# A change to a kernel

A Trainium2 kernel in raw Bass. Each change is traced through the code before it is run; then its result is given, and at the end why.

## The inputs

From the reference program:

~~~python
kernel_name = 'mk_xattn_ffn_d1_seqx_r4_11aa29'
~~~

The reference program's inputs, by name, type and shape:

~~~text
x: float32 [8, 512, 256]
ctx_2048: float32 [8, 512, 512]
mask_BxS2_fk1: float32 [8, 512]
L0_xattn_W_src: float32 [512, 512]
L0_xattn_b_src: float32 [512]
L0_xattn_W_tgt: float32 [256, 256]
L0_xattn_b_tgt: float32 [256]
L0_xattn_W_out: float32 [256, 512]
L0_xattn_b_out: float32 [256]
L0_ffn_gate_w: float32 [16, 256]
L0_ffn_w_gate: float32 [16, 256, 128]
L0_ffn_w_up: float32 [16, 256, 128]
L0_ffn_w_down: float32 [16, 128, 256]
L0_ffn_sw_gate: float32 [256, 128]
L0_ffn_sw_up: float32 [256, 128]
L0_ffn_sw_down: float32 [128, 256]
~~~

## The kernel

This version passes the check below. Parts that the changes do not touch are left out, as marked.

~~~python
from collections import Counter
from contextlib import ExitStack
import concourse.bass as bass
from concourse import mybir
F32 = mybir.dt.float32
F32R = mybir.dt.float32r
I32 = mybir.dt.int32
ALU = mybir.AluOpType
ACT = mybir.ActivationFunctionType
AX = mybir.AxisListType
B, S, D, F = 8, 512, 256, 512
HEADS, HD = 8, 32
E, H = 16, 128
NG = 2 * B
NU = 8 * NG
LN_EPS = 1e-5
# ... lines 17 to 23 stand in the diff
LAG = 2
NH = LAG + 1
N_LN1, N_LN2, N_GROWS, N_GATE = 24, 28, 18, 14
TODO = [(b, e) for b in range(B) for e in range(E + 1)]
def order():
    def chain(name, count, *key):
        return [(name, *key, i) for i in range(count)]
    out = []
    def run(c, k=None):
        k = len(c) if k is None else min(k, len(c))
        out.extend(c[:k])
        del c[:k]
    def pieces(g):
        if g >= NG:
            return []
        b, j = divmod(g, 2)
        own = [(0, [("q", g)]), (0.5, [("cut_q", g)]), (1.25, [("k", g)]),
               (1.5, [("cut_k", g), ("bias_row", g), ("stack", g, 0), ("stack", g, 1)] if g < 2 else
                [("cut_k", g), ("stack", g, 0), ("stack", g, 1)]),
               (3.5, [("stack", g, 2)]),
               (5.5, [("stack", g, 3)] if g < 2 else [("bias_row", g), ("stack", g, 3)]),
               (3, [("y", b, 0, j)]), (2, [("v", b, j)])]
        if j == 0:
            return [(0, [("mask_bias", b)]), *own]
        own.append((7.75, [("load_x", b + 2), ("load_mask", b + 2)] if b + 2 < B else []))
        if b + 1 < B:
            own += [((4.75, 5, 5.5, 6, 6.5, 7.5)[k], ahead(b + 1, k)) for k in range(6)]
        return own
    def ahead(b, part):
        if part >= 4:
            return [("turn_x", b, part - 4)]
# ... lines 55 to 60 stand in the diff
    run(ln, 8)
    out.append(("wt_hi",))
    out.extend(("ctx", 0, k) for k in range(4))
    out.append(("ws_hi",))
# ... lines 65 to 71 stand in the diff
    out += [("k", 0), ("cut_k", 0), ("bias_row", 0), *[("stack", 0, h) for h in range(4)]]
# ... lines 73 to 79 stand in the diff
        out.append(("scores", n))
    out += [("k", 1), ("cut_q", 1), ("cut_k", 1), ("load_mask", 2), ("bias_row", 1), ("stack", 1, 0), ("stack", 1, 1),
            *both_max(0, 3, range(4)), ("shift", 0, 1), ("stack", 1, 2), ("stack", 1, 3)]
    for k in range(6):
# ... lines 84 to 90 stand in the diff
        if g + 1 < NG:
            when = [(t, n // 2, n % 2) for n, t in enumerate((0, 0.5, 1, 1.5, 2.5, 3.5, 4.5, 5.5))]
            if g == 0:
                when = [(min(t + 1, 7), h, p) for t, h, p in when]
            for at, h, p in when:
                slots[at] += both_max(g + 1, h, (2 * p, 2 * p + 1))
            slots[2.5 if g else 3.5].append(("shift", g + 1, 0))
            slots[7.5].append(("shift", g + 1, 1))
        if g + 2 < NG:
# ... lines 100 to 109 stand in the diff
            slots[6].append(("early_w", 1))
            for n in range(3, 8):
                slots[n + 0.75] += norm[:7]
                del norm[:7]
        if g == NG - 1:
            slots[0].append(("early_w", 2))
            slots[1].append(("turn_x2", 0, 0))
            slots[2].append(("turn_x2", 0, 1))
            slots[3].append(("early_w", 3))
            slots[4].append(("early_w", 4))
            slots[5.75] += gating[:1]
# ... lines 121 to 143 stand in the diff
    def load_c(upto):
        nonlocal cb
        while cb < min(upto, B * E) and cb // E in turned:
            out.append(("load_c", cb))
# ... lines 148 to 188 left out
COUNT = {}
_seen = Counter()
for _step in ORDER:
# ... lines 192 to 199 stand in the diff
BANK_BEFORE = dict(zip(RING3[3:], RING3)) | dict(zip(RING2[2:], RING2))
class Waiter:
    def __init__(self, engine):
        self.engine, self.passed = engine, {}
    def wait_ge(self, sem, value):
        if self.passed.get(sem.name, 0) < value:
            self.passed[sem.name] = value
            self.engine.wait_ge(sem, value)
def hi3(ah, al, bh, bl):
    return [(ah, bh), (ah, bl), (al, bh)]
def f32(ap):
    return ap.bitcast(F32)
def build(nc, x, ctxT, mask, WsT, bs_k, bs_v, WtT, bt, WoT, bo, gate, wg, wu, wd, ident, out):
    cscr = nc.dram_tensor("combine_scratch", (B, E, S), F32, kind="Internal").ap()
    with ExitStack() as top:
        made = {}
        def sem(name):
            if name not in made:
                made[name] = top.enter_context(nc.semaphore(name))
            return made[name]
        P = [top.enter_context(nc.psum_tensor(f"ps{i}", [128, 512], F32)) for i in range(4)]
        STP = [top.enter_context(nc.psum_tensor(f"pst{i}", [128, 2, 512], F32)) for i in range(2)]
        GP = [P[0][:, :], P[1][:, :], STP[1][:, 0, :], STP[1][:, 1, :]]
        YP = STP[0]
        at_first_end = ORDER.index(("first_ends",))
        early_steps = set(ORDER[:at_first_end])
        def bank(step):
            return P[BANK[step] + (0 if step in early_steps else 2)][:, :]
# ... lines 228 to 230 left out
        ID = sb("ident_sb", [128, 128])
# ... lines 232 to 236 left out
        s1 = maker(p1)
        early_at = -(-nc.sbuf_base // 32) * 32
        CR = s1("ctx_raw", [128, 4, S])
        CH, CL = s1("ctx_h", [128, 4, S], F32R), s1("ctx_l", [128, 4, S], F32R)
        WSh, WSl = s1("wsrc_h", [128, 4, 512], F32R), s1("wsrc_l", [128, 4, 512], F32R)
        WTh, WTl = s1("wtgt_h", [128, 2, D], F32R), s1("wtgt_l", [128, 2, D], F32R)
        FB = s1("f_buf", [128, 2, S])
        PH = {n: s1(f"{n}_h", [128, S], F32R) for n in "qk"}
        PL = {n: s1(f"{n}_l", [128, S], F32R) for n in "qk"}
# ... lines 246 to 273 stand in the diff
            size = 4
            for n in shape[1:]:
# ... lines 276 to 290 left out
        HHB, HLB = s2("hh", [128, NH, S], F32R), s2("hl", [128, NH, S], F32R)
# ... lines 292 to 294 left out
        DNh, DNl = (WX[:, :, 1024 + D * n:1024 + D * n + D] for n in range(2))
        def count(*step):
            return COUNT[step]
        def bank_free(step):
            s = BANK_BEFORE.get(step)
# ... lines 300 to 307 stand in the diff
                return sem("y_add"), COUNT[s]
            if kind == "max":
                return sem("max"), COUNT[s]
            if kind == "shift":
# ... lines 312 to 321 stand in the diff
                return sem("x2_lo"), COUNT[s]
            if kind == "gating":
                return sem("gating"), N_GATE * s[1] + 1
            if kind == "turn_c":
                return sem("ct"), COUNT[s]
            return sem("o_add"), COUNT[s]
        def stacked(g, h):
# ... lines 329 to 334 stand in the diff
            return sem(f"ld_mask{b % 2}"), 16 * (b // 2 + 1)
        def row_loaded(g):
            return sem(f"bias_row{g % 2}"), 16 * (g // 2 + 1)
# ... lines 338 to 345 left out
        SMALL = 16 * 5
# ... lines 347 to 352 left out
        def load_mask(e, b):
# ... lines 354 to 357 left out
        def rows(ap, n):
            return ap.rearrange("(a n) -> a n", a=1).to_broadcast([128, n])
        def sync_program(engine):
            sp = Waiter(engine)
# ... lines 362 to 367 left out
            for step in ORDER:
                kind = step[0]
                if kind == "first_loads":
                    load_x(engine, 0)
                    engine.dma_start(ID[:, :], ident).then_inc(sem("ld_ident"), 16)
                    engine.dma_start(ws_raw[0], WsT[0:256, :].rearrange("(k p) o -> p k o", p=128)).then_inc(
                        sem("ld_ws0"), 16)
# ... lines 375 to 381 stand in the diff
                    load_mask(engine, 1)
                    engine.dma_start(wo_raw, WoT.rearrange("(k p) o -> p k o", p=128)).then_inc(sem("ld_wo"), 16)
                elif kind == "load_x":
                    if step[1] == 2:
                        sp.wait_ge(sem("ln1"), LN1)
# ... lines 387 to 393 stand in the diff
                    sp.wait_ge(sem("ctx_lo"), 4 * b)
                    load_ctx(engine, b)
                elif kind == "bias_row":
                    g = step[1]
                    sp.wait_ge(sem("ones"), 3)
                    sp.wait_ge(sem("mask_bias"), g // 2 + 1)
# ... lines 400 to 403 left out
                elif kind == "stack":
                    _, g, h = step
                    z, r = g % 2, slice(32 * h, 32 * h + 32)
                    n = sem(f"stack{z}{h}")
                    sp.wait_ge(sem("q_lo"), g + 1)
                    sp.wait_ge(sem("k_lo"), g + 1)
# ... lines 410 to 415 left out
                elif kind == "shift":
                    _, g, a = step
                    sp.wait_ge(sem("nm"), COUNT[step])
# ... lines 419 to 423 left out
                    sp.wait_ge(sem("q_lo"), NG)
                    sp.wait_ge(sem("k_lo"), NG)
                    sp.wait_ge(sem("v_f"), 2 * B)
                    sp.wait_ge(sem("k"), NG)
                    sp.wait_ge(sem("y_add"), COUNT["y", B - 1, 0, 1])
                    sp.wait_ge(sem("x_bo"), B)
                    sp.wait_ge(sem("mask_bias"), B)
# ... lines 431 to 442 left out
                    sp.wait_ge(sem("ct"), b + 1)
# ... lines 444 to 460 left out
        def tensor_program(engine):
# ... lines 462 to 467 left out
            def turns(parts, done):
                for n, (dst, src) in enumerate(parts):
                    k = src.shape[0]
                    ins = engine.transpose(dst, src, ID[0:k, 0:k])
                ins.then_inc(done, 1)
            def own_bank(step):
                free = bank_free(step)
                if free is not None:
                    pe.wait_ge(*free)
                return bank(step)
            pe.wait_ge(sem("ld_ident"), 16)
            for step in ORDER:
# ... lines 480 to 482 left out
                    pe.wait_ge(sem("ln1"), LN1 * (b + 1))
# ... lines 484 to 490 left out
                    pe.wait_ge(sem("wt_lo"), 1)
# ... lines 492 to 499 left out
                    pe.wait_ge(sem("ws_lo"), 2)
# ... lines 501 to 506 left out
                    pe.wait_ge(sem("ws_lo"), 2)
# ... lines 508 to 520 left out
                        pe.wait_ge(sem("ut_lo"), 2 * (b + 1))
# ... lines 522 to 529 left out
                elif kind == "max":
                    _, g, h, q = step
# ... lines 532 to 534 left out
                    ps = own_bank(step)
                    engine.matmul(ps, QS[0:97, z, h, 128 * q:128 * q + 128], KS[0:97, z, h, :], start=True,
                                  stop=True).then_inc(sem("s_max"), 1)
                elif kind == "shift":
                    _, g, a = step
                    pe.wait_ge(sem("max"), COUNT["max", g, 2 * a + 1, 3])
                    ps = own_bank(step)
                    turns([(ps[0:2, 128 * q:128 * q + 128], MX[:, g % 2, q, 2 * a:2 * a + 2]) for q in range(4)],
                          sem("mx_t"))
                elif kind == "scores":
# ... lines 545 to 551 left out
                    if n >= 2:
                        pe.wait_ge(sem("exp"), n - 1)
                    for i in range(2):
                        ins = engine.matmul(STP[n % 2][:, i, :], KS[0:98, z, 2 * a + i, 128 * k:128 * k + 128],
# ... lines 556 to 583 stand in the diff
                    turns([(gb[:, k, :], GW[:, 128 * k:128 * k + 128]) for k in range(2)], sem("gate_t"))
                elif kind == "turn_x2":
                    _, b, j = step
                    pe.wait_ge(sem("ln2"), LN2 * (b + 1) - 3)
                    ps = own_bank(step)
                    turns([(ps[:, 128 * q:128 * q + 128], XM[:, q, 128 * j:128 * j + 128]) for q in range(4)], sem("x2_t"))
                elif kind == "gating" and step[2] == 0:
# ... lines 591 to 594 left out
                    for q in range(4):
                        tok = slice(128 * q, 128 * q + 128)
                        ins = mms(lp[:, q, :], [y for k in range(2) for y in
                                                hi3(X2h[:, b % 2, k, tok], X2l[:, b % 2, k, tok], GTh[:, k, :], GTl[:, k, :])])
                    ins.then_inc(sem("logit"), 1)
                elif kind == "turn_c":
                    b = step[1]
                    pe.wait_ge(sem("gating"), N_GATE * (b + 1))
# ... lines 603 to 612 stand in the diff
                    b, e = TODO[n]
                    z = b % 2
# ... lines 615 to 622 left out
                elif kind == "down":
# ... lines 624 to 629 left out
                    for j in range(2):
                        o = slice(128 * j, 128 * j + 128)
                        ins = mms(YP[:, j, :], hi3(DNh[:, e, o], DNl[:, e, o], HHB[:, w, :], HLB[:, w, :]),
                                  start=e == 0, stop=e == E)
                    ins.then_inc(sem("dn"), 1)
                elif kind == "store":
                    _, b, half = step
# ... lines 637 to 640 left out
        def scalar_program(engine):
            act = Waiter(engine)
            def copy(dst, src, func=ACT.Copy, **kw):
                return engine.activation(dst, src, func, **kw)
            for step in ORDER:
# ... lines 646 to 652 left out
                elif kind == "ctx":
                    _, b, k = step
# ... lines 655 to 664 left out
                    act.wait_ge(sem("ld_wo"), 16)
                    copy(WOh[:, :, :], wo_raw).then_inc(sem("wo_hi"), 1)
                elif kind == "turn_x":
                    _, b, j = step
                    act.wait_ge(sem("x_t"), 2 * b + j + 1)
                    if b > 0:
                        act.wait_ge(sem("y"), COUNT["y", b - 1, 0, 1])
                        act.wait_ge(sem("q"), 2 * b)
                    copy(XTh[:, j, :], bank(step)).then_inc(sem("xt_hi"), 1)
                elif kind == "cut_q":
                    g = step[1]
                    act.wait_ge(sem("q_f"), g + 1)
# ... lines 677 to 690 stand in the diff
                        prev = [s for s in ORDER if s[0] == "shift"][COUNT[step] - 2]
                        act.wait_ge(*nm_loaded(prev[1], prev[2]))
                    copy(NM[:, :], bank(step)[0:2, :], scale=-1.0).then_inc(sem("nm"), 1)
                elif kind == "scores":
# ... lines 695 to 718 stand in the diff
                        act.wait_ge(*bank_free(step))
                    copy(bank(step)[0:E, 0:D], GW[:, :], ACT.Square, accum_out=GN[:, :]).then_inc(sem("gate_sq"), 1)
                elif step == ("grows", N_GROWS - 1):
                    act.wait_ge(sem("gate_t"), 1)
                    gb = bank(step)[:, 0:2 * E].rearrange("p (k e) -> p k e", k=2)
                    copy(GTh[:, :, :], gb).then_inc(sem("gate_hi"), 1)
                elif kind == "second_starts":
                    act.wait_ge(sem("ctx_lo"), 4 * B)
                    act.wait_ge(sem("q_lo"), NG)
                    act.wait_ge(sem("k_lo"), NG)
                    act.wait_ge(sem("v_f"), 2 * B)
                    act.wait_ge(sem("k"), NG)
                    act.wait_ge(sem("y_add"), COUNT["y", B - 1, 0, 1])
                    act.wait_ge(sem("x_bo"), B)
# ... lines 733 to 740 left out
                elif kind == "turn_x2":
                    _, b, j = step
# ... lines 743 to 746 left out
                elif kind == "gating" and step[2] == 0:
                    b = step[1]
                    act.wait_ge(sem("gating"), N_GATE * b + 1)
                    copy(SC[:, :, :], LG[:, :, :], ACT.Tanh, scale=0.5).then_inc(sem("tanh"), 1)
                elif kind == "turn_c":
                    b = step[1]
                    act.wait_ge(sem("c_t"), b + 1)
                    if b > 0:
# ... lines 755 to 765 stand in the diff
                    if n >= 2:
                        act.wait_ge(sem("hq"), n - 1)
                    copy(SG[:, n % 2, :], GP[2 * n % 4], ACT.Silu).then_inc(sem("silu"), 1)
# ... lines 769 to 783 left out
        def rsqrt(dve, done, at, tag, v, y, i):
            a, b = small[tag, "a"][:, :], small[tag, "b"][:, :]
            dve.wait_ge(done, at)
            if i == 0:
                ins = dve.engine.tensor_scalar(a.bitcast(I32), v.bitcast(I32), 1, None, ALU.arith_shift_right)
            elif i == 1:
                ins = dve.engine.tensor_scalar(y.bitcast(I32), a.bitcast(I32), -1, RSQRT_SEED, ALU.mult, ALU.add)
            elif i % 3 == 2:
                ins = dve.engine.scalar_tensor_tensor(out=a, in0=y, scalar=-0.5, in1=y, op0=ALU.mult, op1=ALU.mult)
            elif i % 3 == 0:
                ins = dve.engine.tensor_tensor(b, a, v, ALU.mult)
# ... lines 795 to 797 left out
        def vector_program(engine):
            dve = Waiter(engine)
            for step in ORDER:
# ... lines 801 to 803 left out
                    at, done = LN1 * b + i, sem("ln1")
# ... lines 805 to 826 left out
                    engine.tensor_tensor(WTl[:, :, :], wt_raw, f32(WTh[:, :, :]), ALU.subtract).then_inc(sem("wt_lo"), 1)
# ... lines 828 to 832 left out
                            sem("ws_lo"), 1)
                elif kind == "mask_bias":
# ... lines 835 to 838 left out
                    engine.tensor_scalar(MR[:, b % 2, :], MB[96:97, b % 2, :], 0.0, MASKED, ALU.is_equal,
                                         ALU.mult).then_inc(sem("mask_bias"), 1)
                elif kind == "turn_x":
                    _, b, j = step
# ... lines 843 to 877 stand in the diff
                    dve.wait_ge(sem("y"), COUNT[step])
                    if part == 0:
                        dve.wait_ge(sem("x_bo"), b + 1)
                    else:
                        dve.wait_ge(sem("y_add"), COUNT["y", b, 0, half])
                    engine.tensor_tensor(xs, bank(step).rearrange("p (n d) -> p n d", n=2), xs, ALU.add).then_inc(
                        sem("y_add"), 1)
                elif kind == "max":
                    _, g, h, q = step
                    dve.wait_ge(sem("s_max"), COUNT[step])
# ... lines 888 to 911 stand in the diff
                        dve.wait_ge(sem("gate_sq"), 1)
                        engine.tensor_scalar(GN[:, :], GN[:, :], 1e-30, None, ALU.max).then_inc(done, 1)
# ... lines 914 to 927 left out
                    dve.wait_ge(sem("q_lo"), NG)
                    dve.wait_ge(sem("x_bo"), B)
# ... lines 930 to 978 left out
                elif kind == "gating":
                    _, b, i = step
                    done, base = sem("gating"), N_GATE * b
# ... lines 982 to 1000 left out
                    elif i == 11:
                        dve.wait_ge(done, base + 11)
                        engine.reciprocal(TS8[:, :, :], TS8[:, :, :]).then_inc(done, 1)
                    elif i == 12:
                        engine.tensor_tensor(SC[:, :, :], SC[:, :, :], REP[:, :, :], ALU.subtract).then_inc(done, 1)
                    elif i == 13:
                        dve.wait_ge(done, base + 13)
# ... lines 1008 to 1016 stand in the diff
                    b, e = TODO[n]
                    w = n % 2
# ... lines 1019 to 1031 left out
                elif kind == "store":
                    _, b, half = step
# ... lines 1034 to 1040 left out
        def gpsimd_program(engine):
            pool = Waiter(engine)
            for step in ORDER:
                kind = step[0]
                if kind == "ones":
                    engine.memset(f32(QS[96:98, :, :, :]), 1.0).then_inc(sem("ones"), 1)
# ... lines 1047 to 1064 stand in the diff
                    engine.tensor_tensor(WOl[:, :, :], wo_raw, f32(WOh[:, :, :]), ALU.subtract).then_inc(sem("wo_lo"), 1)
# ... lines 1066 to 1078 stand in the diff
                    gl = GUl[:, e].rearrange("p a k h -> p (a k) h")
                    pool.wait_ge(sem("w_hi"), 2 * i + 1)
                    engine.tensor_tensor(gl, WR[:, e % NR, 0:4, :], f32(gh), ALU.subtract).then_inc(sem("w_lo"), 1)
                    pool.wait_ge(sem("w_hi"), 2 * i + 2)
                    engine.tensor_tensor(DNl[:, e, :], WR[:, e % NR, 4:6, :].rearrange("p a b -> p (a b)"),
                                         f32(DNh[:, e, :]), ALU.subtract).then_inc(sem("w_lo"), 1)
# ... lines 1085 to 1091 left out
def kernel(x, ctx_2048, mask_BxS2_fk1, L0_xattn_W_src, L0_xattn_b_src, L0_xattn_W_tgt, L0_xattn_b_tgt,
# ... lines 1093 to 1099 left out
    ins = {
        "x": c(a(x).reshape(B * S, D)),
        "ctxT": c(a(ctx_2048).reshape(B * S, F).T),
# ... lines 1103 to 1109 stand in the diff
        "bo": c(a(L0_xattn_b_out)),
        "gate": c(a(L0_ffn_gate_w)),
# ... lines 1112 to 1123 left out
~~~

## The check

Each version is built for the chip and then run in the instruction-level simulator with its race detector on. The run must end, and the outputs must be finite and agree with the reference within bounds. A version can fail by a data race, a semaphore race, a deadlock, NaN or inf, wrong values, a read of memory that it has not written, or a refusal by the build. The simulator fills memory that was never written with NaN and refuses most reads of bytes that still belong to an earlier tile. The race detector takes semaphore waits and drains, with what follows from them, as order. Queue order serves between TensorE's matmuls and transposes, except in the row-tile case below; on another engine it does not order a compute instruction's write after an earlier compute instruction's read, whatever the distance. It also counts as data races, when nothing orders them, two engines on one PSUM bank and 32-partition quadrant, reads included; two matmuls from different row tiles of one tiling mode into one bank and quadrant; and two Pool instructions in which different Q7 cores both read or both write the same 16 partitions, the cores being counted from each operand's start partition. A wait on an engine's compute instruction covers its earlier compute instructions. Most reads of SBUF or PSUM bytes last written under another tensor's name are refused, padding included.

## Change 1, to the kernel above

~~~diff
--- before.py
+++ after.py
@@ -17,7 +17,8 @@
 L2_EPS = 1e-12
 MASKED = -1e30
 RSQRT_SEED = 0x5F3759DF
-NB = 4
+NB = 6
+SLOTS = (0, 1, 2, 3, 4, 5, 0, 1, 4, 5, 2, 3, 0, 1, 4, 5)
 NR = 3
 NC = 4
 NEARLY = 5
@@ -55,6 +56,8 @@
         return [("ctx", b, part)] + ([("load_ctx", b + 1)] if part == 3 and b + 1 < B else [])
     def both_max(g, h, qs):
         return [("max", g, h, q) for q in qs]
+    def ln1_of(b):
+        return chain("ln1", N_LN1, b) + [("x_bo", b)]
     out.append(("first_loads",))
     out.append(("ones",))
     ln = chain("ln1", N_LN1, 0)
@@ -65,7 +68,7 @@
     run(ln)
     out += [("load_x", 2), ("load_ctx", 1), ("wt_lo",), ("mask_bias", 0), ("turn_x", 0, 0), ("turn_x", 0, 1),
             ("ws_lo",), ("wo",)]
-    ln = chain("ln1", N_LN1, 1)
+    ln = ln1_of(1)
     run(ln, 6)
     out += [("q", 0), ("cut_q", 0)]
     run(ln, 10)
@@ -73,7 +76,7 @@
     for half in range(2):
         out.append(("v", 0, half))
         run(ln, 6)
-    out += [*both_max(0, 0, range(4)), ("y", 0, 0, 0), *both_max(0, 1, range(4)), ("y", 0, 0, 1), ("shift", 0, 0)]
+    out += [("bo",), ("x_bo", 0), *both_max(0, 0, range(4)), ("y", 0, 0, 0), *both_max(0, 1, range(4)), ("y", 0, 0, 1), ("shift", 0, 0)]
     run(ln)
     out += [*both_max(0, 2, range(4)), ("q", 1)]
     for n in range(2):
@@ -84,7 +87,6 @@
         out += ahead(1, k)
     grows = chain("grows", N_GROWS)
     norm, gating = chain("ln2", N_LN2, 0), chain("gating", N_GATE, 0)
-    late = []
     for g in range(NG):
         b, j = divmod(g, 2)
         slots = {n / 4: [] for n in range(32)}
@@ -100,10 +102,17 @@
             for at, p in pieces(g + 2):
                 slots[min(at + 2, 7.25) if g == 0 and at < 7.25 else at] += p
         if g > 0:
-            slots[5].append(("turn_u", (g - 1) // 2, (g - 1) % 2))
+            slots[0.5].append(("turn_s", g - 1))
+            slots[1.75] += [("turn_r", g - 1), ("cut_u", g - 1)]
+        slots[0.25].append(("e_add", g, 0, 0))
+        slots[1.25].append(("e_add", g, 0, 1))
+        slots[3.75].append(("e_add", g, 1, 0))
+        slots[5.25].append(("e_add", g, 1, 1))
+        slots[4.75].append(("attend", g, 0))
+        slots[7.25].append(("attend", g, 1))
         if j == 0 and b > 0:
-            slots[6].append(("y", b - 1, 1, 0))
-            slots[7].append(("y", b - 1, 1, 1))
+            slots[5].append(("y", b - 1, 1, 0))
+            slots[6].append(("y", b - 1, 1, 1))
         if g == NG - 2:
             slots[2.25].append(("second_starts",))
             slots[4].append(("early_w", 0))
@@ -121,23 +130,17 @@
             slots[6] += gating[1:6]
             slots[6.75] += gating[6:11]
             slots[7.5] += gating[11:]
-        c = grows if g == 1 else chain("ln1", N_LN1, b + 2) if j == 0 and b + 2 < B else []
+        c = grows if g == 1 else ln1_of(b + 2) if j == 0 and b + 2 < B else []
         for s in range(8):
             n = 8 * g + s
             out.extend(slots[s])
             if n + 2 < NU:
                 out.append(("scores", n + 2))
-            out.extend(slots[s + 0.25] + slots[s + 0.5])
-            out.append(("attend", n))
-            if late:
-                out.append(late.pop(0))
-            if n % 4 == 3:
-                late.append(("finish", n))
-            out.extend(slots[s + 0.75])
+            out.extend(slots[s + 0.25] + slots[s + 0.5] + slots[s + 0.75])
             run(c, 4)
         run(c)
-    out += late
-    out += [("turn_u", B - 1, 1), ("turn_c", 0), ("y", B - 1, 1, 0), ("y", B - 1, 1, 1), ("first_ends",)]
+    out += [("turn_s", NG - 1), ("turn_c", 0), ("turn_r", NG - 1), ("cut_u", NG - 1), ("y", B - 1, 1, 0),
+            ("y", B - 1, 1, 1), ("first_ends",)]
     cb, split = 0, NEARLY
     turned = {0}
     tail = []
@@ -192,8 +195,8 @@
     _seen[_step[0]] += 1
     COUNT[_step] = _seen[_step[0]]
 RING3 = [s for s in ORDER[:ORDER.index(("first_ends",))]
-         if s[0] in ("q", "k", "v", "y", "max", "shift", "turn_x", "turn_u", "finish", "turn_x2", "turn_c")
-         or s in (("gating", 0, 0), ("grows", 0), ("grows", N_GROWS - 1))]
+         if s[0] in ("q", "k", "v", "y", "max", "shift", "turn_x", "turn_s", "turn_r", "turn_x2", "turn_c", "bo")
+         or s[0] == "attend" and s[2] == 1 or s in (("gating", 0, 0), ("grows", 0), ("grows", N_GROWS - 1))]
 RING2 = [s for s in ORDER[ORDER.index(("first_ends",)):]
          if s[0] in ("turn_x2", "turn_c", "store") or (s[0] == "gating" and s[2] == 0)]
 BANK = {s: i % 3 for i, s in enumerate(RING3)} | {s: i % 2 for i, s in enumerate(RING2)}
@@ -246,28 +249,28 @@
         XTh, XTl = s1("xt_h", [128, 2, S], F32R), s1("xt_l", [128, 2, S], F32R)
         XN = s1("xn", [128, 4, D])
         MB = s1("mask_rows", [128, 2, S])
-        BV, BO = s1("bv_rows", [128, D]), s1("bo_rows", [128, D])
+        BVB, BO = s1("bv_cols", [128, 2, 128]), s1("bo_rows", [128, D])
         late_at = nc.sbuf_base
         WOh, WOl = s1("wout_h", [128, 4, D], F32R), s1("wout_l", [128, 4, D], F32R)
         QS, KS = s1("q_stack", [128, 2, 4, S], F32R), s1("k_stack", [128, 2, 4, S], F32R)
-        VB = s1("v_buf", [128, 2, 4, HEADS, 64])
+        VB = s1("v_buf", [128, 2, 4, HEADS, HD])
         EB = s1("e_buf", [128, NB, 2, S])
-        UB = s1("u_buf", [128, 4, D])
-        BK, BT = s1("bk", [128, 2]), s1("bt", [128, 2])
-        OS = s1("o_sb", [128, 2, S])
-        MR = s1("mask_bias_rows", [97, 2, S], F32R)[96:97, :, :]
+        ES = s1("e_sums", [128, 2, 2, S])
+        UB, OS, SS = s1("u_buf", [128, S]), s1("o_sb", [128, S]), s1("sum_sb", [128, S])
+        ON = s1("ones_sb", [128, 128])
+        BK, BT, BV = s1("bk", [128, 2]), s1("bt", [128, 2]), s1("bv", [128, 2])
+        shift_rows = s1("shift_rows", [97, 2, S], F32R)
+        MR, NM = shift_rows[96:97, :, :], shift_rows[0:2, 0, :]
         MX = s1("mx", [128, 2, 4, 4])
-        NM = s1("nm", [2, S], F32R)
         ST1, MV1, RS1 = s1("st1", [128, 4, 6]), s1("mv1", [128, 4, 2]), s1("rs1", [128, 4])
         VE1 = s1("ve1", [128, 4])
-        RU = s1("ru", [128, 4, 2, 1])
+        RU = s1("ru", [128, 4, 4, 1])
         GW = s1("gate_sb", [E, D])
         GN, GR = s1("gate_n", [E, 1]), s1("gate_r", [E, 1])
         UTh, UTl = s1("ut_h", [128, 2, S], F32R), s1("ut_l", [128, 2, S], F32R)
         wt_raw = EB[:, 0, :, :].rearrange("p a b -> p (a b)")[:, 0:512].rearrange("p (k o) -> p k o", k=2)
         wo_raw = EB[:, 1, :, :].rearrange("p a b -> p (a b)").rearrange("p (k o) -> p k o", k=4)
-        ws_raw = [FB[:, :, :].rearrange("p a b -> p (a b)").rearrange("p (k o) -> p k o", k=2),
-                  UB[:, :, :].rearrange("p t d -> p (t d)").rearrange("p (k o) -> p k o", k=2)]
+        ws_raw = [EB[:, n, :, :].rearrange("p a b -> p (a b)").rearrange("p (k o) -> p k o", k=2) for n in (2, 3)]
         place = [early_at]
         def s2(name, shape, dt=F32):
             t = nc.alloc_sbuf_tensor_at(name, shape, dt, offset=place[0])
@@ -300,8 +303,12 @@
             if s is None:
                 return None
             kind = s[0]
-            if kind in ("q", "k"):
-                return sem(f"{kind}_f"), COUNT[s]
+            if kind == "q":
+                return sem("q_f"), COUNT[s]
+            if kind == "k":
+                return sem("k_lo"), COUNT[s]
+            if kind == "bo":
+                return sem("bo"), 1
             if kind == "v":
                 return sem("v_f"), COUNT[s]
             if kind == "y":
@@ -312,10 +319,12 @@
                 return sem("nm"), COUNT[s]
             if kind == "turn_x":
                 return sem("xt_lo"), COUNT[s]
-            if kind == "turn_u":
-                return sem("ut_lo"), COUNT[s]
-            if kind == "finish":
-                return sem("o_norm"), 2 * COUNT[s]
+            if kind == "attend":
+                return sem("s_sb"), s[1] + 1
+            if kind == "turn_s":
+                return sem("recip"), COUNT[s]
+            if kind == "turn_r":
+                return sem("u_norm"), COUNT[s]
             if kind == "grows":
                 return (sem("gate_sq"), 1) if s[1] == 0 else (sem("gate_lo"), 1)
             if kind == "turn_x2":
@@ -329,6 +338,8 @@
             return sem(f"stack{g % 2}{h}"), 96 * (g // 2 + 1)
         def scores_done(g, h):
             return sem("s_t"), COUNT["scores", 8 * g + 4 * (h // 2) + 3]
+        def burst_done(g, part):
+            return sem("av"), 2 * g + part + 1
         def x_loaded(b):
             return sem(f"ld_x{b % 2}"), 16 * (b // 2 + 1)
         def mask_loaded(b):
@@ -375,7 +386,7 @@
                     engine.dma_start(ws_raw[1], WsT[256:512, :].rearrange("(k p) o -> p k o", p=128)).then_inc(
                         sem("ld_ws1"), 16)
                     load_mask(engine, 0)
-                    for dst, src in ((BT, bt), (BK, bs_k), (BV, rows(bs_v, D)), (BO, rows(bo, D)),
+                    for dst, src in ((BT, bt), (BK, bs_k), (BV, bs_v), (BO, rows(bo, D)),
                                      (GW, gate)):
                         engine.dma_start(dst[:, :], src).then_inc(sem("ld_small"), 16)
                     load_x(engine, 1)
@@ -387,7 +398,8 @@
                     load_x(engine, step[1])
                 elif kind == "load_mask":
                     b = step[1]
-                    sp.wait_ge(sem("k_f"), count("k", 2 * b - 3))
+                    sp.wait_ge(sem("q_f"), count("q", 2 * b - 3))
+                    sp.wait_ge(sem("mask_bias"), b - 1)
                     load_mask(engine, b)
                 elif kind == "load_ctx":
                     b = step[1]
@@ -556,28 +568,46 @@
                                             QS[0:98, z, 2 * a + i, :], start=True, stop=True)
                     ins.then_inc(sem("s_t"), 1)
                 elif kind == "attend":
-                    n = step[1]
-                    g, a, k = n // 8, n // 4 % 2, n % 4
-                    b, hh = g // 2, 4 * (g % 2) + 2 * a
+                    _, g, part = step
+                    b, hh = g // 2, 4 * (g % 2)
                     pe.wait_ge(sem("v_f"), 2 * (b + 1))
-                    pe.wait_ge(sem("exp"), n + 1)
-                    if k == 0 and n >= 4:
-                        pe.wait_ge(sem("o_sb"), n // 4)
-                    for i in range(2):
-                        ins = engine.matmul(P[3][64 * i:64 * i + 64, :], VB[:, b % 2, k, hh + i, :],
-                                            EB[:, n % NB, i, :], start=k == 0, stop=k == 3)
+                    if part == 0 and g > 0:
+                        pe.wait_ge(sem("o_sb"), g)
+                    for k in (0, 1) if part == 0 else (2, 3):
+                        pe.wait_ge(sem("exp"), 8 * g + 4 + k + 1)
+                        for i in range(4):
+                            ins = engine.matmul(P[3][32 * i:32 * i + 32, :], VB[:, b % 2, k, hh + i, :],
+                                                EB[:, SLOTS[(8 * g + 4 * (i // 2) + k) % 16], i % 2, :],
+                                                start=k == 0, stop=k == 3)
+                    if part == 1:
+                        ps = own_bank(step)
+                        for i in range(4):
+                            engine.matmul(ps[32 * i:32 * i + 32, :], ON[:, 0:32],
+                                          EB[:, SLOTS[(8 * g + 4 * (i // 2) + 3) % 16], i % 2, :],
+                                          start=True, stop=False)
+                        pe.wait_ge(sem("e_add"), COUNT["e_add", g, 1, 1])
+                        for i in range(4):
+                            ins = engine.matmul(ps[32 * i:32 * i + 32, :], ON[:, 0:32], ES[:, i // 2, i % 2, :],
+                                                start=False, stop=True)
                     ins.then_inc(sem("av"), 1)
-                elif kind == "finish":
-                    i = step[1] // 4
-                    pe.wait_ge(sem("o_sb"), i + 1)
+                elif kind == "turn_s":
+                    g = step[1]
+                    pe.wait_ge(sem("s_sb"), g + 1)
                     ps = own_bank(step)
-                    turns([(ps[:, 128 * q:128 * q + 128], OS[:, i % 2, 128 * q:128 * q + 128]) for q in range(4)],
-                          sem("o_t"))
-                elif kind == "turn_u":
-                    _, b, j = step
-                    pe.wait_ge(sem("o_norm"), 2 * 2 * (2 * b + j + 1))
+                    turns([(ps[:, 128 * q:128 * q + 128], SS[:, 128 * q:128 * q + 128]) for q in range(4)], sem("s_turned"))
+                elif kind == "turn_r":
+                    g = step[1]
+                    pe.wait_ge(sem("recip"), g + 1)
                     ps = own_bank(step)
-                    turns([(ps[:, 128 * q:128 * q + 128], UB[:, q, 128 * j:128 * j + 128]) for q in range(4)], sem("u_t"))
+                    turns([(ps[:, 128 * q:128 * q + 128], RU[:, q, :, :].to_broadcast([128, 4, HD])) for q in range(4)],
+                          sem("r_turned"))
+                elif kind == "bo":
+                    pe.wait_ge(sem("ld_wo"), 16)
+                    pe.wait_ge(sem("bv_cols"), 2)
+                    ps = own_bank(step)
+                    for k in range(2):
+                        ins = engine.matmul(ps[:, 0:D], BVB[:, k, :], wo_raw[:, 2 + k, :], start=k == 0, stop=k == 1)
+                    ins.then_inc(sem("bo_t"), 1)
                 elif kind == "grows" and step[1] == N_GROWS - 1:
                     pe.wait_ge(sem("gate_n"), N_GROWS - 4)
                     gb = own_bank(step)[:, 0:2 * E].rearrange("p (k e) -> p k e", k=2)
@@ -603,10 +633,10 @@
                     ps = own_bank(step)
                     turns([(ps[0:E, 128 * q:128 * q + 128], LG[:, q, :]) for q in range(4)], sem("c_t"))
                 elif kind == "first_ends":
-                    for s in RING3[-3:]:
-                        pe.wait_ge(*{"y": (sem("y_add"), COUNT["y", B - 1, 1, 1]), "turn_c": (sem("ct"), 1),
-                                     "turn_u": (sem("ut_lo"), 2 * B)}[s[0]])
-                    pe.wait_ge(sem("o_sb"), NU // 4)
+                    pe.wait_ge(sem("y_add"), COUNT["y", B - 1, 1, 1])
+                    pe.wait_ge(sem("ct"), 1)
+                    pe.wait_ge(sem("u_norm"), NG)
+                    pe.wait_ge(sem("o_sb"), NG)
                     pe.wait_ge(sem("exp"), NU)
                 elif kind == "gate_up":
                     n = step[1]
@@ -677,14 +707,22 @@
                     if g > 0:
                         for h in range(4):
                             act.wait_ge(*stacked(g - 1, h))
-                    copy(PH["q"][:, :], FB[:, 0, :]).then_inc(sem("q_hi"), 1)
+                    copy(PH["q"][:, :], FB[:, g % 2, :]).then_inc(sem("q_hi"), 1)
                 elif kind == "cut_k":
                     g = step[1]
-                    act.wait_ge(sem("k_f"), g + 1)
+                    act.wait_ge(sem("k"), g + 1)
+                    act.wait_ge(sem("ld_small"), SMALL)
                     if g > 0:
                         for h in range(4):
                             act.wait_ge(*stacked(g - 1, h))
-                    copy(PH["k"][:, :], FB[:, 1, :]).then_inc(sem("k_hi"), 1)
+                    copy(PH["k"][:, :], bank(("k", g)), ACT.Identity, bias=BK[:, g % 2:g % 2 + 1]).then_inc(sem("k_hi"), 1)
+                elif kind == "v":
+                    _, b, half = step
+                    act.wait_ge(sem("v"), COUNT[step])
+                    if b >= 2:
+                        act.wait_ge(*burst_done(2 * b - 3, 1))
+                    copy(VB[:, b % 2, 2 * half:2 * half + 2, :, :].rearrange("p n h d -> p (n h d)"), bank(step)).then_inc(
+                        sem("v_f"), 1)
                 elif kind == "shift":
                     act.wait_ge(sem("mx_t"), COUNT[step])
                     if COUNT[step] > 1:
@@ -695,24 +733,29 @@
                     n = step[1]
                     act.wait_ge(sem("s_t"), n + 1)
                     if n < NB:
+                        act.wait_ge(sem("wt_lo"), 1)
+                        act.wait_ge(sem("ws_lo"), 2)
                         act.wait_ge(sem("wo_lo"), 1)
+                        act.wait_ge(sem("bo_t"), 1)
                     else:
-                        act.wait_ge(sem("av"), n - NB + 1)
-                    copy(EB[:, n % NB, :, :], STP[n % 2][:, :, :], ACT.Exp, scale=HD ** -0.5).then_inc(sem("exp"), 1)
-                elif kind == "attend":
-                    n = step[1]
-                    if n % 4 == 3:
-                        i = n // 4
-                        act.wait_ge(sem("av"), n + 1)
-                        if i >= 2:
-                            act.wait_ge(sem("o_t"), i - 1)
-                        copy(OS[:, i % 2, :], P[3][:, :]).then_inc(sem("o_sb"), 1)
-                elif kind == "turn_u":
-                    _, b, j = step
-                    act.wait_ge(sem("u_t"), 2 * b + j + 1)
-                    if b > 0:
-                        act.wait_ge(sem("y"), COUNT["y", b - 1, 1, 1])
-                    copy(UTh[:, j, :], bank(step)).then_inc(sem("ut_hi"), 1)
+                        m = max(m for m in range(n) if SLOTS[m % 16] == SLOTS[n % 16])
+                        act.wait_ge(*burst_done(m // 8, m % 4 // 2))
+                        if m % 4 < 3:
+                            act.wait_ge(sem("e_add"), COUNT["e_add", m // 8, m // 4 % 2, m % 4 // 2])
+                    copy(EB[:, SLOTS[n % 16], :, :], STP[n % 2][:, :, :], ACT.Exp, scale=HD ** -0.5).then_inc(sem("exp"), 1)
+                elif kind == "attend" and step[2] == 1:
+                    g = step[1]
+                    act.wait_ge(*burst_done(g, 1))
+                    if g > 0:
+                        act.wait_ge(sem("u_norm"), g)
+                    copy(SS[:, :], bank(step)).then_inc(sem("s_sb"), 1)
+                    copy(OS[:, :], P[3][:, :]).then_inc(sem("o_sb"), 1)
+                elif kind == "cut_u":
+                    g = step[1]
+                    act.wait_ge(sem("u_norm"), g + 1)
+                    if g >= 2:
+                        act.wait_ge(sem("y"), COUNT["y", g // 2 - 1, 1, 1])
+                    copy(UTh[:, g % 2, :], UB[:, :]).then_inc(sem("ut_hi"), 1)
                 elif step == ("grows", 0):
                     act.wait_ge(sem("ld_small"), SMALL)
                     if bank_free(step) is not None:
@@ -755,11 +798,10 @@
                         act.wait_ge(sem("st_ct"), 16 * b)
                     copy(CT[:, :], bank(step)[0:E, :]).then_inc(sem("ct"), 1)
                 elif kind == "first_ends":
-                    act.wait_ge(sem("av"), NU)
-                    act.wait_ge(sem("o_norm"), NU // 2)
+                    act.wait_ge(sem("av"), 2 * NG)
+                    act.wait_ge(sem("u_norm"), NG)
                     act.wait_ge(sem("y_add"), COUNT["y", B - 1, 1, 1])
-                    act.wait_ge(sem("u_t"), 2 * B)
-                    act.wait_ge(sem("o_t"), NU // 4)
+                    act.wait_ge(sem("ut_lo"), NG)
                 elif kind == "gate_up":
                     n = step[1]
                     act.wait_ge(sem("gu"), 2 * n + 1)
@@ -843,35 +885,30 @@
                     dve.wait_ge(sem("xt_hi"), 2 * b + j + 1)
                     engine.tensor_tensor(XTl[:, j, :], bank(step), f32(XTh[:, j, :]), ALU.subtract).then_inc(
                         sem("xt_lo"), 1)
-                elif kind in ("q", "k"):
+                elif kind == "q":
                     g = step[1]
                     b, j = divmod(g, 2)
-                    fb, bias = (0, BT) if kind == "q" else (1, BK)
-                    dve.wait_ge(sem(kind), g + 1)
+                    dve.wait_ge(sem("q"), g + 1)
                     dve.wait_ge(*mask_loaded(b))
                     dve.wait_ge(sem("ld_small"), SMALL)
-                    if kind == "q":
-                        dve.wait_ge(*((sem("ws_lo"), 2) if g == 0 else (sem("q_lo"), g)))
-                    else:
-                        dve.wait_ge(*((sem("ws_lo"), 2) if g == 0 else (sem("k_lo"), g)))
-                    engine.scalar_tensor_tensor(out=FB[:, fb, :], in0=bank(step), scalar=bias[:, j:j + 1],
-                                                in1=MB[:, b % 2, :], op0=ALU.add, op1=ALU.mult).then_inc(sem(f"{kind}_f"), 1)
+                    if g >= 2:
+                        dve.wait_ge(sem("q_lo"), g - 1)
+                    engine.scalar_tensor_tensor(out=FB[:, g % 2, :], in0=bank(step), scalar=BT[:, j:j + 1],
+                                                in1=MB[:, b % 2, :], op0=ALU.add, op1=ALU.mult).then_inc(sem("q_f"), 1)
                 elif kind == "cut_k":
                     g = step[1]
                     dve.wait_ge(sem("k_hi"), g + 1)
-                    engine.tensor_tensor(PL["k"][:, :], FB[:, 1, :], f32(PH["k"][:, :]), ALU.subtract).then_inc(
-                        sem("k_lo"), 1)
-                elif kind == "v":
-                    _, b, half = step
-                    dve.wait_ge(sem("v"), COUNT[step])
-                    dve.wait_ge(sem("ld_small"), SMALL)
-                    dve.wait_ge(sem("ones"), 3)
-                    if b >= 2:
-                        dve.wait_ge(sem("av"), 16 * (b - 1))
-                    bv = BV[:, :].rearrange("p (a h d) -> p a h d", a=1, h=HEADS).to_broadcast([128, 2, HEADS, HD])
-                    engine.tensor_tensor(VB[:, b % 2, 2 * half:2 * half + 2, :, 0:HD],
-                                         bank(step).rearrange("p (n h d) -> p n h d", n=2, h=HEADS), bv,
-                                         ALU.add).then_inc(sem("v_f"), 1)
+                    engine.scalar_tensor_tensor(out=PL["k"][:, :], in0=bank(("k", g)), scalar=BK[:, g % 2:g % 2 + 1],
+                                                in1=f32(PH["k"][:, :]), op0=ALU.add, op1=ALU.subtract).then_inc(
+                                                    sem("k_lo"), 1)
+                elif kind == "bo":
+                    for k in range(2):
+                        dve.wait_ge(sem("ld_small"), SMALL)
+                        dve.wait_ge(sem("ones"), 3)
+                        engine.tensor_scalar(BVB[:, k, :], ON[:, :], BV[:, k:k + 1], None, ALU.mult).then_inc(
+                            sem("bv_cols"), 1)
+                    dve.wait_ge(sem("bo_t"), 1)
+                    engine.tensor_tensor(BO[:, :], bank(step)[:, 0:D], BO[:, :], ALU.add).then_inc(sem("bo"), 1)
                 elif kind == "y":
                     _, b, part, half = step
                     xs = X1[:, 4 * b + 2 * half:4 * b + 2 * half + 2, :]
@@ -888,24 +925,20 @@
                     if g >= 2:
                         dve.wait_ge(sem("mx_t"), COUNT["shift", g - 2, h // 2])
                     engine.tensor_reduce(MX[:, g % 2, q, h:h + 1], bank(step), AX.X, ALU.max).then_inc(sem("max"), 1)
-                elif kind == "finish":
-                    i = step[1] // 4
-                    g, a = i // 2, i % 2
-                    o = bank(step).rearrange("p (q h c) -> p q h c", q=4, h=2)
-                    at = 128 * (g % 2) + 64 * a
-                    dst = UB[:, :, at:at + 64].rearrange("p q (h d) -> p q h d", h=2)
-                    dve.wait_ge(sem("o_t"), i + 1)
-                    engine.reciprocal(RU[:, :, :, :], o[:, :, :, HD:HD + 1]).then_inc(sem("o_norm"), 1)
-                    dve.wait_ge(sem("o_norm"), 2 * i + 1)
-                    if g >= 2:
-                        dve.wait_ge(sem("u_t"), g - 1)
-                    engine.tensor_tensor(dst, o[:, :, :, 0:HD], RU[:, :, :, :].to_broadcast([128, 4, 2, HD]),
-                                         ALU.mult).then_inc(sem("o_norm"), 1)
-                elif kind == "turn_u":
-                    _, b, j = step
-                    dve.wait_ge(sem("ut_hi"), 2 * b + j + 1)
-                    engine.tensor_tensor(UTl[:, j, :], bank(step), f32(UTh[:, j, :]), ALU.subtract).then_inc(
-                        sem("ut_lo"), 1)
+                elif kind == "turn_s":
+                    g = step[1]
+                    dve.wait_ge(sem("s_turned"), g + 1)
+                    if g > 0:
+                        dve.wait_ge(sem("r_turned"), g)
+                    engine.reciprocal(RU[:, :, :, :], bank(step).rearrange("p (q h d) -> p q h d", q=4, h=4)[:, :, :, 0:1]
+                                      ).then_inc(sem("recip"), 1)
+                elif kind == "turn_r":
+                    g = step[1]
+                    dve.wait_ge(sem("r_turned"), g + 1)
+                    dve.wait_ge(sem("o_sb"), g + 1)
+                    if g > 0:
+                        dve.wait_ge(sem("ut_lo"), g)
+                    engine.tensor_tensor(UB[:, :], bank(step), OS[:, :], ALU.mult).then_inc(sem("u_norm"), 1)
                 elif kind == "grows":
                     i, done = step[1], sem("gate_n")
                     if i == 1:
@@ -1008,9 +1041,8 @@
                         engine.tensor_tensor(LG[:, :, :], SC[:, :, :], TS8[:, :, :].to_broadcast([128, 4, E]),
                                              ALU.mult).then_inc(done, 1)
                 elif kind == "first_ends":
-                    dve.wait_ge(sem("av"), NU)
-                    dve.wait_ge(sem("o_t"), NU // 4)
-                    dve.wait_ge(sem("u_t"), 2 * B)
+                    dve.wait_ge(sem("av"), 2 * NG)
+                    dve.wait_ge(sem("ut_lo"), NG)
                     dve.wait_ge(sem("y"), COUNT["y", B - 1, 1, 1])
                 elif kind == "gate_up":
                     n = step[1]
@@ -1047,18 +1079,18 @@
                     pool.wait_ge(sem("ones"), 1)
                     engine.memset(f32(KS[96:98, :, :, :]), 1.0).then_inc(sem("ones"), 1)
                     pool.wait_ge(sem("ones"), 2)
-                    engine.memset(VB[:, :, :, :, HD:64], 1.0).then_inc(sem("ones"), 1)
+                    engine.memset(ON[:, :], 1.0).then_inc(sem("ones"), 1)
                 elif kind == "ctx":
                     _, b, k = step
                     pool.wait_ge(sem("ctx_hi"), 4 * b + k + 1)
                     engine.tensor_tensor(CL[:, k, :], CR[:, k, :], f32(CH[:, k, :]), ALU.subtract).then_inc(
                         sem("ctx_lo"), 1)
-                elif kind == "ln1" and step[2] == N_LN1 - 1:
+                elif kind == "x_bo":
                     b = step[1]
                     xs = X1[:, 4 * b:4 * b + 4, :]
                     bo4 = BO[:, :].rearrange("p (a d) -> p a d", a=1).to_broadcast([128, 4, D])
                     pool.wait_ge(sem("ln1"), LN1 * (b + 1))
-                    pool.wait_ge(sem("ld_small"), SMALL)
+                    pool.wait_ge(sem("bo"), 1)
                     engine.tensor_tensor(xs, xs, bo4, ALU.add).then_inc(sem("x_bo"), 1)
                 elif kind == "wo":
                     pool.wait_ge(sem("wo_hi"), 1)
@@ -1066,13 +1098,31 @@
                 elif kind == "cut_q":
                     g = step[1]
                     pool.wait_ge(sem("q_hi"), g + 1)
-                    engine.tensor_tensor(PL["q"][:, :], FB[:, 0, :], f32(PH["q"][:, :]), ALU.subtract).then_inc(
+                    engine.tensor_tensor(PL["q"][:, :], FB[:, g % 2, :], f32(PH["q"][:, :]), ALU.subtract).then_inc(
                         sem("q_lo"), 1)
+                elif kind == "e_add":
+                    _, g, a, i = step
+                    n = 8 * g + 4 * a
+                    pool.wait_ge(sem("exp"), n + 2 + i)
+                    if i == 0:
+                        if g > 0:
+                            pool.wait_ge(*burst_done(g - 1, 1))
+                        first = EB[:, SLOTS[n % 16], :, :]
+                    else:
+                        pool.wait_ge(sem("e_add"), COUNT["e_add", g, a, 0])
+                        first = ES[:, a, :, :]
+                    engine.tensor_tensor(ES[:, a, :, :], first, EB[:, SLOTS[(n + 1 + i) % 16], :, :], ALU.add).then_inc(
+                        sem("e_add"), 1)
+                elif kind == "cut_u":
+                    g = step[1]
+                    pool.wait_ge(sem("ut_hi"), g + 1)
+                    engine.tensor_tensor(UTl[:, g % 2, :], UB[:, :], f32(UTh[:, g % 2, :]), ALU.subtract).then_inc(
+                        sem("ut_lo"), 1)
                 elif kind == "first_ends":
-                    pool.wait_ge(sem("av"), NU)
-                    pool.wait_ge(sem("u_t"), 2 * B)
+                    pool.wait_ge(sem("av"), 2 * NG)
+                    pool.wait_ge(sem("u_norm"), NG)
                     pool.wait_ge(sem("y"), COUNT["y", B - 1, 1, 1])
-                    pool.wait_ge(sem("ut_lo"), 2 * B)
+                    pool.wait_ge(sem("ut_hi"), NG)
                 elif kind == "split_w":
                     e, i = step[1], W_AT[step[1]] - 1
                     gh = GUh[:, e].rearrange("p a k h -> p (a k) h")
@@ -1103,7 +1153,7 @@
         "mask": c(a(mask_BxS2_fk1)),
         "WsT": c(a(L0_xattn_W_src).T),
         "bs_k": c(a(L0_xattn_b_src)[0:D].reshape(2, 128).T),
-        "bs_v": c(a(L0_xattn_b_src)[D:2 * D]),
+        "bs_v": c(a(L0_xattn_b_src)[D:2 * D].reshape(2, 128).T),
         "WtT": c(a(L0_xattn_W_tgt).T),
         "bt": c(a(L0_xattn_b_tgt).reshape(2, 128).T),
         "WoT": c(a(L0_xattn_W_out).T),
~~~

### Trace

1. Hunks in the diff's order.
 - `NB` goes 4 to 6, and a `SLOTS` table of 16 is added for `EB`.
 - `ln1_of(b)` is `chain("ln1", ...)` plus `("x_bo", b)`. It replaces the chain for batch 1 and for batches 2 to 7.
 - `("bo",), ("x_bo", 0)` go in before the first `max` steps.
 - `late`, `finish` and `turn_u` go. `turn_s`, `turn_r`, `cut_u`, `e_add` and two-part `attend` come in. `y` part 1 moves to slots 5 and 6.
 - `RING3` (three PSUM banks) takes the new steps.
 - Buffers: `BVB`, `VB` without its ones half, `ES`, smaller `UB`/`OS`, `SS`, `ON`, `NM` inside `shift_rows`, and `ws_raw` in `EB` slots 2 and 3.
 - `bank_free` gets entries on `k_lo`, `bo`, `s_sb`, `recip` and `u_norm`.
 - SP: `BV` load shape; `load_mask` waits on `q_f` and `mask_bias`.
 - PE: bursts, sums by ones, `turn_s`, `turn_r`, `bo`, new end waits.
 - ACT: `cut_k` from PSUM, the `v` copy, new `exp` waits, `cut_u`.
 - DVE: `q` alone, `cut_k` from PSUM, `bo`, reciprocal, normalisation.
 - Pool: `ON`, `x_bo` as its own step, `e_add`, `cut_u`.
 - Host: `bs_v` reshaped to columns.

2. `SLOTS`: does a new exp overwrite a slot still in use? n=0..5 take slots 0..5. n=6 takes slot 0, m=0: it waits `burst_done(0, 0)`, av>=1, and `e_add` (0,0,0). Burst (0,0) reads scores 0, 1, 4, 5 and waits exp>=6, which n=5 gives. Scores 6 stands before that burst in ORDER, but PE does not need exp 7 for either, so there is no cycle. n=10 takes slot 2, m=2, burst (0,1). n=14 takes slot 4, m=8, burst (1,0), which needs exp>=14, given by n=13. n=16 takes slot 0, m=12, burst (1,0). n=22 takes slot 0, m=16. The pattern then repeats. Closed by `m = max(m for m in range(n) ...)` with its two waits.

3. `e_add`: (g,a,0) adds scores n and n+1 after exp>=n+2. (g,a,1) adds n+2 after exp>=n+3 and after the first add. k=3 comes straight from `EB` in the sum matmuls. Reuse of `ES` waits `burst_done(g - 1, 1)`. All four k are summed once. The four sum groups write partitions 32i..32i+31, each a separate quadrant, so each `start=True` clears only its own bits, as the Trainium skill's PSUM page gives the zero region.

4. Raw weights in `EB`: exps with n<6 wait `wt_lo`, `ws_lo` 2, `wo_lo` and `bo_t`. The readers of all four raw slots are covered.

5. `k` without the mask: can masked keys leak? `KS` row 96 carries -1e30 for masked keys, so exp gives 0. `q` is still multiplied by the mask. For `cut_k`, ACT reads the bank, then DVE reads it after `k_hi`, and the bank is released at `k_lo`. DVE has one PSUM tensor input. Closed.

6. The bias of v folded into `BO`: normalised weights sum to 1, so bv times rows 256..511 of Wo can be a constant. `wo_raw[:, 2 + k, :]` are those rows. PE `bo` waits `ld_wo` and `bv_cols` 2. Its bank: the ring runs turn_x, turn_x, q0, k0, v00, v01, bo, so the predecessor is k0, and `k_lo`>=1 frees it. No cycle there.

7. Where does `x_bo` for batch 1 fall relative to batch 0? `ln = ln1_of(1)` has 24 + 1 = 25 entries. The runs printed are `run(ln, 6)`, `run(ln, 10)`, then `run(ln, 6)` twice in the `for half` loop. After 6 + 10 + 6 = 22 entries, three remain: ("ln1",1,22), ("ln1",1,23), ("x_bo",1). The second `run(ln, 6)` takes all three. Only then does `out += [("bo",), ("x_bo", 0), ...]` follow. ORDER is therefore x_bo 1, bo, x_bo 0. The later `run(ln)` is empty.

8. Does the reversed order deadlock? Pool meets ("x_bo",1) first and waits `ln1`>=2*LN1, which DVE's earlier steps give, then `bo`>=1. The `bo` path uses DVE (`ld_small`, and `ones` 3, which is already past on Pool) and PE. Nothing on that path needs a Pool step after x_bo 1. It advances.

9. What does it do to counts? Pool's x_bo 1 adds to `X1[:, 4:8]` and raises `x_bo` to 1. x_bo 0 then does `engine.tensor_tensor(xs, xs, bo4, ALU.add)` on `X1[:, 0:4]` and raises it to 2. DVE at ("y",0,0,0) runs `dve.wait_ge(sem("x_bo"), b + 1)`, that is 1. The batch 1 add meets this wait. DVE then reads and writes `X1[:, 0:2]` with `xs` as in1 and as output, while Pool may still be reading or writing the same bytes.

10. Does another chain order x_bo 0 before that DVE write? Before y(0,0,0), DVE runs bo and four max reduces. Those wait on `s_max` from PE, whose operands come from stack DMAs waiting on `q_lo` and `k_lo`; Pool's `q_lo` increment for g=0 precedes both x_bo steps. DVE also waits `y` from PE. The PE lines for `y` are partly left out, but its inputs are the turned x and the output weights, made by ACT, DVE and Pool's `wo` step, all before x_bo 0. The next printed Pool increments, such as cut_q 1, come later in ORDER than y(0,0,0). No printed wait joins them. y(0,0,1) has the same wait of 1, on `X1[:, 2:4]`.

11. Could this count as a semaphore race instead? All `x_bo` increments come from one engine in one order, and value 1 is always met by batch 1. The fault is the unordered access to `X1`. Batches 1 to 7 are sound: counts from 2 up include their own add, since the later `ln1_of` runs stay in order.

12. Remaining places. Normalisation: `RU` waits `r_turned` g before rewriting; `UB` waits `ut_lo` g; `SS` waits `u_norm` g, and `OS` follows it on ACT behind the same wait; `P[3]` waits `o_sb` g. `load_mask` for b waits q count of g=2b-3 and `mask_bias` b-1, the two readers of that slot. `VB` reuse waits `burst_done(2 * b - 3, 1)`. `MR` is partition 96 and `NM` is partitions 0 to 1 of one tensor, so they are disjoint. `BVB` is 256 floats like the old `BV`, so `late_at` stays. The later buffers grow by about 4.5 KiB net; the total cannot be formed from the printed lines.

13. Weighing: the slot rotation and bursts close. The reversed x_bo order follows from printed counts alone and does not depend on timing: DVE's first `y` add on batch 0's rows is unordered with Pool's bias add on them. It comes early in the run, before the first exp. The forecast is a data race on `X1`. The remaining doubt is a left-out wait that would order the two.

Verdict before the run: it fails with a data race (chance of passing: 5 in 100).

### Result

The version was refused by the build.

~~~text
AssertionError: matmul: the stationary operand (lhsT) lowers to [[16, 128], [1, 4], [0, 32]], which must be a [K, M] pattern with exactly one free dimension (got 3 dims including the partition dim); slice or rearrange lhsT so its free dims merge (the compiler back end: "RHS AP can only have one free dimension")
  line 1171, in kernel: build(nc, **aps, out=out)
  line 1138, in build: block.tensor(tensor_program)
  line 602, in tensor_program: turns([(ps[:, 128 * q:128 * q + 128], RU[:, q, :, :].to_broadcast([128, 4, HD])) for q in range(4)],
  line 483, in turns: ins = engine.transpose(dst, src, ID[0:k, 0:k])
~~~

## Trying a fix

The message refuses the stationary operand `[[16, 128], [1, 4], [0, 32]]`: 128 partitions of `RU` at 16 floats a row, 4 heads at step 1, and 32 repeats at step 0. Steps 1 and 0 cannot merge into one free dimension. Change 1's `turn_r` line passes this broadcast as `src`. One repair is to supply 128 written columns for each q. `SS` is idle between `s_turned` and the next sum copy, so DVE can widen `RU` into it and keep the small reciprocal.
Step 7 of the trace found the reversed `x_bo` order; it is mended too. Recounting the slots shows one more fault. At g=0, slot 3.25 holds k 2, and slot 3.5 holds two maxes, shift (1,0), then cut_k 2. The shift's bank waits `k_lo` 3, while ACT reaches cut_k 2 only after that shift's `mx_t`: a deadlock.

~~~diff
--- before.py
+++ after.py
@@ -69,5 +69,5 @@
     out += [("load_x", 2), ("load_ctx", 1), ("wt_lo",), ("mask_bias", 0), ("turn_x", 0, 0), ("turn_x", 0, 1),
             ("ws_lo",), ("wo",)]
-    ln = ln1_of(1)
+    ln = chain("ln1", N_LN1, 1)
     run(ln, 6)
     out += [("q", 0), ("cut_q", 0)]
@@ -77,5 +77,5 @@
         out.append(("v", 0, half))
         run(ln, 6)
-    out += [("bo",), ("x_bo", 0), *both_max(0, 0, range(4)), ("y", 0, 0, 0), *both_max(0, 1, range(4)), ("y", 0, 0, 1), ("shift", 0, 0)]
+    out += [("bo",), ("x_bo", 0), ("x_bo", 1), *both_max(0, 0, range(4)), ("y", 0, 0, 0), *both_max(0, 1, range(4)), ("y", 0, 0, 1), ("shift", 0, 0)]
     run(ln)
     out += [*both_max(0, 2, range(4)), ("q", 1)]
@@ -97,5 +97,5 @@
             for at, h, p in when:
                 slots[at] += both_max(g + 1, h, (2 * p, 2 * p + 1))
-            slots[2.5 if g else 3.5].append(("shift", g + 1, 0))
+            slots[2.5 if g else 3.75].append(("shift", g + 1, 0))
             slots[7.5].append(("shift", g + 1, 1))
         if g + 2 < NG:
@@ -598,7 +598,7 @@
                 elif kind == "turn_r":
                     g = step[1]
-                    pe.wait_ge(sem("recip"), g + 1)
+                    pe.wait_ge(sem("r_wide"), g + 1)
                     ps = own_bank(step)
-                    turns([(ps[:, 128 * q:128 * q + 128], RU[:, q, :, :].to_broadcast([128, 4, HD])) for q in range(4)],
+                    turns([(ps[:, 128 * q:128 * q + 128], SS[:, 128 * q:128 * q + 128]) for q in range(4)],
                           sem("r_turned"))
                 elif kind == "bo":
@@ -933,4 +933,7 @@
                     engine.reciprocal(RU[:, :, :, :], bank(step).rearrange("p (q h d) -> p q h d", q=4, h=4)[:, :, :, 0:1]
                                       ).then_inc(sem("recip"), 1)
+                    dve.wait_ge(sem("recip"), g + 1)
+                    engine.tensor_copy(SS[:, :].rearrange("p (q h d) -> p q h d", q=4, h=4),
+                                       RU[:, :, :, :].to_broadcast([128, 4, 4, HD])).then_inc(sem("r_wide"), 1)
                 elif kind == "turn_r":
                     g = step[1]
~~~

The transposes now read plain 128-column slices of `SS`. DVE writes them after `s_turned`, PE reads after `r_wide`, and ACT's next sum copy waits `u_norm`, which follows `r_turned`. x_bo 0 is now first, and shift (1,0) follows cut_k 2 without changing the PSUM ring's order. The patch adds one semaphore and no buffer. The build stopped early, so a wait in a left-out line may still fail; that is the main doubt. Chance of passing: 72 in 100.

The patched version passed the check.

The run confirms that the build accepts the slices of `SS` and that all waits in the patched version can be met; it was not run on a chip. The patch cures the build's refusal and keeps the small reciprocal. It gives up feeding the broadcast straight to PE, for one more DVE copy per g. The moves of `("x_bo", 1)` and of shift (1,0) rest on the printed order; no run tested either alone.

## Why change 1 failed

The rule that the stationary operand has exactly one free dimension comes from the message. Steps 1 and 0 cannot merge, since one merged dimension would need the outer step to be 32 * 0 = 0. Before the change, `RU` was broadcast only as an operand of a DVE multiply, and the printed transposes took plain slices.

Two further faults follow from the printed lines, though no run showed them alone. A count wait names no batch: `x_bo` at 1 means batch 0 only if that add comes first. The old chain kept this order, because the add was part of the last `ln1` step.

The release of a bank must also not stand, in its engine's order, behind a wait that only the bank's next user can satisfy. The `k` bank was released by `k_f`, at the `k` step itself. The change moved the release to `cut_k`, which for k 2 stands behind shift (1,0) in ACT's order.

On a chip. The build refuses this version, so no program exists and nothing reaches a chip.

The trace in hindsight. Step 12 missed the cause. It treated `RU` only as a buffer to be reused, "`RU` waits `r_turned` g before rewriting", and did not write out the operand that `turn_r` gives to the transpose. The shape of `RU`, the `to_broadcast([128, 4, HD])` and `turns` were all printed. The other printed transpose sources, such as `MX[:, g % 2, q, 2 * a:2 * a + 2]`, have a single free dimension.

Step 13 ranked a run-time race first without checking that the build would finish.

The order found in step 7 recounts correctly. The race on `X1` in step 9 follows from it, but no run reached it. In the patched version `("x_bo", 0)` and `("x_bo", 1)` stand in that order, so `x_bo` reaching 1 means batch 0.

Step 5 wrote "Closed" on the release at `k_lo` without asking what ACT must pass before `cut_k`. Step 6 followed the new `k_lo` release only for k0, where `cut_k` comes next in ORDER. It did not ask whether the same holds for k 2, where the slots of g=0 put two maxes and a shift in between.

To carry over. When a change feeds a broadcast or sliced view to a matmul or transpose, write out the [step, count] pairs of the stationary operand and check that its free dimensions merge into one before tracing any semaphore. When it moves a bank's release to a later step, recount what stands between in every slot.
